# A change to a kernel

A Trainium2 kernel in raw Bass. Each change is traced through the code before it is run; then its result is given, and at the end why.

## The inputs

The reference program's inputs, by name, type and shape:

~~~text
x: float32 [32, 128, 128]
ctx_512: float32 [32, 128, 64]
g_xattn: float32 [1]
g_ffn: float32 [1]
L0_xattn_Wq: float32 [128, 1024]
L0_xattn_Wk: float32 [64, 1024]
L0_xattn_Wv: float32 [64, 1024]
L0_xattn_Wo: float32 [1024, 128]
L0_xattn_bo: float32 [128]
L0_ffn_gate_w: float32 [32, 128]
L0_ffn_gate_bias: float32 [32]
L0_ffn_expert_gate: float32 [32, 64, 128]
L0_ffn_expert_up: float32 [32, 64, 128]
L0_ffn_expert_down: float32 [32, 128, 64]
L0_ffn_shared_gate: float32 [128, 128]
L0_ffn_shared_up: float32 [128, 128]
L0_ffn_shared_down: float32 [128, 128]
~~~

## The kernel

This version passes the check below. Parts that the changes do not touch are left out, as marked.

~~~python
from contextlib import ExitStack
import concourse.bass as bass
from concourse import mybir
F32 = mybir.dt.float32
F32R = mybir.dt.float32r
BF16 = mybir.dt.bfloat16
I32 = mybir.dt.int32
ACT = mybir.ActivationFunctionType
ALU = mybir.AluOpType
AX_X = mybir.AxisListType.X
P = 128
NB = 32
D = 128
HEADS, HD, CD = 16, 64, 64
PAIRS = HEADS // 2
CB = 4
NCH = NB // CB
CT = CB * P
NE, EI = 32, 64
# ... lines 20 to 24 left out
WSTEP = WCOLS // NB
SCALE = float(HD) ** -0.5
# ... lines 27 to 38 left out
SLOTS = 6
# ... lines 40 to 51 left out
LATE = {NB - 2: 3, NB - 1: 12}
NORM_AT = {(8, 1): ((NB - 1, 0),), (9, 1): ((NB - 1, 1),)}
def build(nc, x, ctx_nat, ctx_t, g_xattn, g_ffn, wq_t, wk_t, wv_t, wo, bo, router_t, router_bias, experts, out):
    with ExitStack() as stack:
        def sb(name, shape, dt=F32):
            return stack.enter_context(nc.sbuf_tensor(name, shape, dt))
        def sem(name):
            return stack.enter_context(nc.semaphore(name))
        def raw(ap):
            return ap.bitcast(F32)
        def flat(ap, n):
            return ap.rearrange({3: "p a b -> p (a b)", 4: "p a b c -> p (a b c)"}[n])
        x_sb = sb("x_sb", [P, NB, D])
# ... lines 65 to 72 left out
        wq_pair, wk_diag, wv_diag, wo_pair = (
# ... lines 74 to 80 left out
        a_hi = sb("a_hi", [P, PAIRS, P], F32R)
        a_lo = sb("a_lo", [P, PAIRS, P], F32R)
# ... lines 83 to 92 left out
        mean_var = sb("mean_var", [P, 2, NB, 2])
        mean_var_now = sb("mean_var_now", [P, CB, 2])
        ln_small = sb("ln_small", [P, 8, 2 * CB])
        rstd = sb("rstd", [P, 2, NB])
# ... lines 97 to 115 left out
        tail = slice(WCOLS - 2 * 3 * CD, WCOLS)
        keys_hi, keys_lo = (w[:, tail].rearrange("p (s n) -> p s n", s=2) for w in (w_hi, w_lo))
        spare = sb("spare", [P, 2 * CB * NE])
        silu_low, risen = spare[:, 0:CB * NE], spare[:, CB * NE:2 * CB * NE]
        ln_large = spare[:, 0:8 * NB_SEAM].rearrange("p (k n) -> p k n", k=8)
        top_in_group = silu_low.rearrange("p (b g k) -> p b g k", b=CB, g=GROUPS)
        group_score = sb("group_score", [P, CB, GROUPS + 6])
        group_pick = sb("group_pick", [P, CB, 8])
        group_mask = sb("group_mask", [P, CB, GROUPS])
        masked = sb("masked", [P, CB, NE])
        expert_top = sb("expert_top", [P, CB, 8])
        expert_left = sb("expert_left", [P, CB, NE])
        weight = sb("weight", [P, CB, NE])
        weight_inv = sb("weight_inv", [P, CB])
        weight_rows = sb("weight_rows", [NE, CT])
        wbc = sb("wbc", [P, WBC_SLOTS, 2, CT])
        u_raw = (wbc[:, 0:2, :, :], wbc[:, 2:4, :, :], u_even, u_odd)
        rows_dram = nc.dram_tensor("rows_dram", (NCH, NE, CT), F32, kind="Internal").ap()
        inverse_dram = nc.dram_tensor("inverse_dram", (2, 2, 2 * CT), F32, kind="Internal").ap()
        bank = [stack.enter_context(nc.psum_tensor(f"bank{i}", [P, 512], F32)) for i in range(8)]
        scores_ps, ut_ps, small_ps = bank[0:2], bank[6], bank[7]
        st_ps = (bank[2:4], bank[4:6])
        u_ps = st_ps
        g_ps = (bank[0], bank[1], bank[6], bank[2])
        fold_ps = (bank[0], bank[2])
        xt_ps = bank[6:8]
        early_ps = ((bank[6:8], bank[4:6]), (bank[0:2], bank[4:6]))
        gate_ps, up_ps, route_ps, y_ps, misc_ps = bank[0:2], bank[2:5], bank[5], bank[6], bank[7]
        last_y_ps, last_out_ps = (y_ps[:, 0:CT // 2], route_ps[:, 0:CT // 2]), (misc_ps, gate_ps[1])
        x_in = [sem(f"x_in{n}") for n in range(NCH)]
        wqk_in = [sem("wqk_in0"), sem("wqk_in1")]
        wvo_in, small_in, router_in = sem("wvo_in"), sem("small_in"), sem("router_in")
        keys_in = [sem(f"keys_in{b}") for b in range(CB)]
        raw_in = [sem(f"raw_in{b}") for b in range(CB)]
        wraw_in = [sem("wraw_in0"), sem("wraw_in1")]
        maxrow_in = [sem("maxrow_in0"), sem("maxrow_in1")]
        result_free = sem("result_free")
        zeroed, const_step, const_ready = sem("zeroed"), sem("const_step"), sem("const_ready")
        neg_zeroed, neg_ready = sem("neg_zeroed"), sem("neg_ready")
        tanh_ready, bo_ready = sem("tanh_ready"), sem("bo_ready")
        fold_done, ahi_ready, alo_ready, c_ready = (
            sem("fold_done"), sem("ahi_ready"), sem("alo_ready"), sem("c_ready"))
        ln_step, xn_ready = [sem("ln_step"), sem("ln2_step")], sem("xn_ready")
        rstd_step, means_kept = [sem("rstd_step"), sem("rstd2_step")], sem("means_kept")
        newton_step = sem("newton_step")
        early_step, root_ready = sem("early_step"), sem("root_ready")
        xt_done, xhi_ready, xlo_ready = sem("xt_done"), sem("xhi_ready"), sem("xlo_ready")
        xt_begun, xhi_begun, xlo_begun = sem("xt_begun"), sem("xhi_begun"), sem("xlo_begun")
        g_done, ghi_ready, glo_ready = sem("g_done"), sem("ghi_ready"), sem("glo_ready")
# ... lines 165 to 195 left out
        def pairs_of(h):
            return slice(4 * h, 4 * h + 4)
        def rows(q):
            return slice(q * HD, q * HD + HD)
# ... lines 200 to 207 left out
        def halved(half):
            return slice(half * CT // 2, (half + 1) * CT // 2)
# ... lines 210 to 218 left out
        def rstd_level(seq, eng, which, n, batches, level):
# ... lines 220 to 225 left out
            if level == 0:
# ... lines 227 to 231 left out
                eng.tensor_scalar(w, variance, EPS, -0.5, ALU.add, ALU.mult).then_inc(stepped, 1)
# ... lines 233 to 236 left out
            elif level == 2:
                seq.wait_ge(stepped, base + 3)
                eng.tensor_scalar(first_guess, bits, GUESS_SCALE, None, ALU.mult).then_inc(stepped, 1)
            else:
                guesses = (first_guess, odd_guess, even_guess, rstd[:, which, batches])
                seq.wait_ge(stepped, base + level + 1)
                if newton_op == 0:
                    ins = eng.tensor_tensor(square, guesses[i], guesses[i], ALU.mult)
                elif newton_op == 1:
                    ins = eng.tensor_tensor(product, square, w, ALU.mult)
                elif eng is nc.vector:
                    ins = eng.scalar_tensor_tensor(guesses[i + 1], product, 1.5, guesses[i], ALU.add, ALU.mult)
                else:
                    eng.tensor_scalar(product, product, 1.5, None, ALU.add).then_inc(newton_step, 1)
                    seq.wait_ge(newton_step, i + 1)
                    ins = eng.tensor_tensor(guesses[i + 1], product, guesses[i], ALU.mult)
                ins.then_inc(stepped, 1)
# ... lines 254 to 257 left out
        def _(sp):
# ... lines 259 to 268 left out
            def load_max_row(t, parity, before):
                wait_first(maxt_ready, t + 1)
                wait_first(st_done, 4 * before + 4)
                for q in range(2):
                    sp.dma_start(raw(max_rows[q * HD:q * HD + 1, parity, :, :]),
                                 raw(max_t[q * PAIRS:(q + 1) * PAIRS, parity, :])).then_inc(maxrow_in[parity], 16)
# ... lines 275 to 292 left out
            def load_x(n):
                tiles = slice(CB * n, CB * n + CB)
                sp.dma_start(x_sb[:, tiles, :], x[:, tiles, :]).then_inc(x_in[n], 16)
            load_x(0)
            for h in range(2):
                sp.dma_start(wq_pair[:, pairs_of(h), :], wq_t[:, pairs_of(h), :]).then_inc(wqk_in[h], 16)
                if h == 0:
                    sp.wait_ge(zeroed, 1)
                for q in range(2):
                    load_diag(wk_diag, wk_t, q, pairs_of(h), wqk_in[h])
            load_raw(0, 0)
            sp.wait_ge(zeroed, 2)
            for q in range(2):
                load_diag(wv_diag, wv_t, q, slice(0, PAIRS), wvo_in)
            sp.dma_start(wo_pair, wo).then_inc(wvo_in, 16)
# ... lines 308 to 370 left out
            def load_unit_1():
                for q in range(2):
                    wait_first(norm_ready[q], NB - 2)
# ... lines 374 to 395 left out
            spread_sums(NB - 1, CB - 1)
# ... lines 397 to 400 left out
            store_inverse(NB - 1, (NB - 1) % 2)
            load_group(0, 2)
            for q in range(2):
                spread_inverse(NB - 1, (NB - 1) % 2, q)
# ... lines 405 to 407 left out
            for i in range(2):
                wait_first(result_ready, NCH + i)
                b = CB * (NCH - 1) + i * CB // 2
                sp.dma_start(out[:, b:b + CB // 2, :],
                             result[:, halved(i)].rearrange("p (b d) -> p b d", b=CB // 2)).then_inc(halves_out[i], 16)
# ... lines 413 to 416 left out
        def _(pool):
            nc.gpsimd.memset(wk_diag, 0.0).then_inc(zeroed, 1)
            nc.gpsimd.memset(wv_diag, 0.0).then_inc(zeroed, 1)
            nc.gpsimd.memset(ones_col[:], 1.0).then_inc(const_step, 1)
            nc.gpsimd.memset(ident[:], 0.0).then_inc(const_step, 1)
            nc.gpsimd.memset(raw(max_rows[:]), 0.0).then_inc(const_ready, 1)
# ... lines 423 to 429 left out
            def split_context(b, t, c):
# ... lines 431 to 433 left out
                nc.gpsimd.tensor_tensor(ctx_hi[:, b, :], ctx_raw[:, b, :], ones_col[:].broadcast_to([P, P]), ALU.mult)\
                    .then_inc(ctxhi_ready, 1)
                pool.wait_ge(ctxhi_ready, t + 1)
                nc.gpsimd.tensor_tensor(ctx_lo[:, b, :], ctx_raw[:, b, :], raw(ctx_hi[:, b, :]), ALU.subtract)\
                    .then_inc(ctx_ready, 1)
            def split_keys(b, t, c):
                pool.wait_ge(keys_in[b], 16 * c + 16)
                wait(pool, u_done, 4 * (t - 2) + 4)
                nc.gpsimd.tensor_tensor(keys_hi[:, b % 2, :], ctx_keys[:, b, :], ones_col[:].broadcast_to([P, 3 * CD]),
                                        ALU.mult).then_inc(keyshi_ready, 1)
                pool.wait_ge(keyshi_ready, t + 1 - HALVED_FROM)
                nc.gpsimd.tensor_tensor(keys_lo[:, b % 2, :], ctx_keys[:, b, :], raw(keys_hi[:, b % 2, :]), ALU.subtract)\
                    .then_inc(keyslo_ready, 1)
            def split_weights(slot, t, nth, contexts):
# ... lines 448 to 450 left out
                nc.gpsimd.tensor_tensor(w_hi[:, cols], w_raw[:, slot, :], ones_col[:].broadcast_to([P, WSTEP]),
                                        ALU.mult).then_inc(wsplit_hi, 1)
                pool.wait_ge(wsplit_hi, t + 1)
                nc.gpsimd.tensor_tensor(w_lo[:, cols], w_raw[:, slot, :], raw(w_hi[:, cols]), ALU.subtract)\
# ... lines 455 to 458 left out
                nc.gpsimd.tensor_tensor(tile, tile, bo_gated[:], ALU.add).then_inc(bias_added, 1)
            for b in range(CB):
                split_context(b, b, 0)
            pool.wait_ge(ctx_ready, CB)
            pool.wait_ge(const_ready, 6)
            def x2t_low(c, parity):
                pool.wait_ge(x2hi_ready, c + 1)
                nc.gpsimd.tensor_tensor(x2t_lo[:, parity, :], x2t[:], raw(x2t_hi[:, parity, :]), ALU.subtract)\
                    .then_inc(x2lo_ready, 1)
            def inverse_root(which, n, batches):
                for level in range(GUESS_LEVELS, RSTD_LEVELS):
                    rstd_level(pool, nc.gpsimd, which, n, batches, level)
            def attention(c, first, last):
                for b in range(CB):
                    t = CB * c + b
                    if not first and not last:
                        split_keys(b, t, c)
                    split_weights(b % 2, t, 2 * c + b // 2, NB if last else t + CB)
# ... lines 477 to 486 stand in the diff
                for u in range(UNITS - 2 if last else UNITS):
                    n = UNITS * c + u
                    pool.wait_ge(hidhi_ready, n + 1)
                    wait(pool, down_done, free_of(SLOTS, c, u))
                    nc.gpsimd.tensor_tensor(hid_lo[:, u % SLOTS, :], hid[:, u % HIDS, :], raw(hid_hi[:, u % SLOTS, :]),
                                            ALU.subtract).then_inc(hidlo_ready, 1)
                    if u == 4 and not last:
                        x2t_low(c + 1, 1 - parity)
            in_all_chunks(experts_low)
        @block.scalar
        def _(act):
            def xt_high(i):
                act.wait_ge(xt_done, i + 1)
                wait(act, g_done, 8 * i)
                nc.scalar.activation(xnt_hi[:], ut_ps[:], ACT.Copy).then_inc(xhi_ready, 1)
            def xt_high_half(half):
                act.wait_ge((xt_begun, xt_done)[half], 1)
                nc.scalar.activation(xnt_hi[:, halved(half)], xt_ps[half][:, halved(half)], ACT.Copy)\
                    .then_inc((xhi_begun, xhi_ready)[half], 1)
            def g_high(g, ring, banks=range(4), ps=g_ps):
                for j in banks:
                    act.wait_ge(g_done, 4 * g + j + 1)
                    wait(act, st_done, 8 * g - 8)
                    nc.scalar.activation(g_hi[:, ring, 2 * j:2 * j + 2, :],
                                         ps[j][:].rearrange("p (h n) -> p h n", h=2), ACT.Copy)\
                        .then_inc(ghi_ready, 1)
            def max_out(t, parity, loads_before):
                act.wait_ge(maxt_done, t + 1)
                wait(act, maxrow_in[parity], 32 * loads_before)
                nc.scalar.activation(max_t[:, parity, :], small_ps[0:HEADS, 0:P], ACT.Copy).then_inc(maxt_ready, 1)
            def u_out(t, slot, h, q):
                act.wait_ge(u_done, 4 * t + 2 * h + q + 1)
                if h == 0 and (not isinstance(t, int) or t >= CB):
                    act.wait_ge(norm_ready[q], t - CB + 1)
                held = slice(0, CD + 1 if q == 0 else P)
                nc.scalar.activation(u_raw[slot][held, q, h, :], u_ps[h][q][held, :], ACT.Copy).then_inc(u_ready, 1)
            def x2t_out(c, ps=misc_ps):
                act.wait_ge(xt_done, NCH + c + 1)
                wait(act, x2lo_ready, c)
                nc.scalar.activation(x2t[:], ps[:], ACT.Copy).then_inc(x2t_ready, 1)
            def x2t_high(c, parity):
                act.wait_ge(x2t_ready, c + 1)
                wait(act, up_done, UNITS * (c - 1))
                nc.scalar.activation(x2t_hi[:, parity, :], x2t[:], ACT.Copy).then_inc(x2hi_ready, 1)
            def sigmoid_high(c, ps=route_ps):
                act.wait_ge(logits_done, c + 1)
                nc.scalar.activation(ps[:, 3 * CB * NE:4 * CB * NE], ps[:, 0:CB * NE], ACT.Tanh, scale=0.5).then_inc(sig_ready, 1)
            def sigmoid_low(c, ps=route_ps):
# ... lines 535 to 551 stand in the diff
            act.wait_ge(small_in, 16 * 3)
# ... lines 553 to 561 stand in the diff
                                     early_ps[0][0][i][:].rearrange("p (h n) -> p h n", h=4),
                                     ACT.Copy, scale=tanh_g[:, 0:1]).then_inc(c_ready, 1)
            def exp_of(t, h, q):
                k = 2 * h + q
                act.wait_ge(st_done, 4 * t + k + 1)
                wait(act, u_done, 4 * t + k - 3)
                nc.scalar.activation(probs_t[:, k, :, :], st_ps[h][q][:].rearrange("p (h n) -> p h n", h=4), ACT.Exp)\
                    .then_inc(exp_ready, 1)
            def probs_high(t):
                act.wait_ge(exp_ready, 4 * t + 2)
                wait(act, u_done, 4 * t - 2)
                for q in range(2):
                    nc.scalar.activation(p_hi[q], probs_t[:, q, :, :].rearrange("p h n -> p (h n)"), ACT.Copy)\
                        .then_inc(phi_ready, 1)
            def attention(c, first, last):
                for b in range(CB):
                    t = CB * c + b
                    exp_of(t, 0, 0)
                    exp_of(t, 0, 1)
# ... lines 581 to 588 left out
                    if last and b == 1:
                        x2t_out(0, ut_ps)
# ... lines 591 to 597 left out
                    if last and b == 1:
                        sigmoid_high(0, ut_ps)
                    if b % 2 == 1 and not last:
                        g_high(2 * c + 2 + b // 2, b // 2)
# ... lines 602 to 605 left out
                    if last and b == 1:
                        sigmoid_low(0, ut_ps)
            def weights_out(c, ps=misc_ps):
                act.wait_ge(wt_done, c + 1)
                wait(act, rows_out, 16 * c)
                nc.scalar.activation(weight_rows[:], ps[0:NE, :], ACT.Copy).then_inc(wt_ready, 1)
            in_chunks(act, attention)
            weights_out(0, y_ps)
            def hidden_high(c, u):
                act.wait_ge(hid_ready, UNITS * c + u + 1)
                wait(act, down_done, free_of(SLOTS, c, u))
                nc.scalar.activation(hid_hi[:, u % SLOTS, :], hid[:, u % HIDS, :], ACT.Copy).then_inc(hidhi_ready, 1)
            def y_out(c):
                act.wait_ge(down_done, UNITS * (c + 1))
                nc.scalar.activation(y_t, y_ps[:], ACT.Copy).then_inc(yt_ready, 1)
            def last_y_out(half):
                if half == 0:
# ... lines 623 to 625 left out
                nc.scalar.activation(y_t[:, halved(half)], last_y_ps[half], ACT.Copy).then_inc(yt_ready, 1)
# ... lines 627 to 656 left out
        def _(dve):
# ... lines 658 to 683 left out
            def apply(which, t, batches=range(CB)):
                for b in batches:
                    nc.vector.tensor_scalar(xn[:, b, :], tile_of(t + b),
                                            mean_var[:, which, bass.ds(t + b, 1), 0], rstd[:, which, bass.ds(t + b, 1)],
                                            ALU.subtract, ALU.mult).then_inc(xn_ready, 1)
# ... lines 689 to 696 left out
            def xt_low(i):
                dve.wait_ge(xhi_ready, i + 1)
                nc.vector.tensor_tensor(xnt_lo[:], ut_ps[:], raw(xnt_hi[:]), ALU.subtract).then_inc(xlo_ready, 1)
            def xt_low_half(half):
                dve.wait_ge((xhi_begun, xhi_ready)[half], 1)
                nc.vector.tensor_tensor(xnt_lo[:, halved(half)], xt_ps[half][:, halved(half)], raw(xnt_hi[:, halved(half)]),
                                        ALU.subtract).then_inc((xlo_begun, xlo_ready)[half], 1)
            def g_low(g, ring, banks=range(4), ps=g_ps):
                for j in banks:
                    dve.wait_ge(ghi_ready, 4 * g + j + 1)
                    nc.vector.tensor_tensor(g_lo[:, ring, 2 * j:2 * j + 2, :],
                                            ps[j][:].rearrange("p (h n) -> p h n", h=2),
                                            raw(g_hi[:, ring, 2 * j:2 * j + 2, :]), ALU.subtract)\
                        .then_inc(glo_ready, 1)
# ... lines 711 to 717 left out
            def probs_low(t):
                for q in range(2):
                    dve.wait_ge(phi_ready, 2 * (t - HALVED_FROM) + q + 1)
                    wait(dve, u_done, 4 * (t - 1) + q + 1)
                    nc.vector.tensor_tensor(p_lo[q], probs_t[:, q, :, :].rearrange("p h n -> p (h n)"),
                                            raw(p_hi[q]), ALU.subtract).then_inc(plo_ready, 1)
# ... lines 724 to 727 left out
            def normalise(t, slot, q):
                dve.wait_ge(inverse_in[q], 16 * t + 16)
                wait(dve, attn_done, t - 1)
                nc.vector.tensor_tensor(u_t[rows(q), slot % 2, :, :].rearrange("p i n -> p (i n)"),
                                        u_raw[slot][rows(q), q, :, :].rearrange("p h n -> p (h n)"),
                                        inverse_bc[rows(q), :, :].rearrange("p h n -> p (h n)"), ALU.mult)\
                    .then_inc(norm_ready[q], 1)
            def normalise_half(t, slot, q, h):
                dve.wait_ge(inverse_in[q], 16 * t + 16)
                wait(dve, attn_done, t - 1)
                ins = nc.vector.tensor_tensor(u_t[rows(q), slot % 2, pairs_of(h), :].rearrange("p i n -> p (i n)"),
                                              u_raw[slot][rows(q), q, h, :], inverse_bc[rows(q), h, :], ALU.mult)
                if h == 1:
                    ins.then_inc(norm_ready[q], 1)
# ... lines 742 to 746 left out
            def step(ins):
                ins.then_inc(route_step, 1)
# ... lines 749 to 767 left out
            def sigmoid_high(c):
# ... lines 769 to 773 left out
                step(nc.vector.tensor_scalar(risen, quarter(3), 0.5, 0.5, ALU.mult, ALU.add))
            def sigmoid_low(c):
                so_far(c)
                step(nc.vector.tensor_tensor(quarter(1), silu_low, quarter(1), ALU.mult))
            def sigmoid_rise(c):
                so_far(c)
                step(nc.vector.tensor_tensor(risen, risen, quarter(1), ALU.subtract))
            def sigmoid_risen(c):
                so_far(c)
                step(nc.vector.scalar_tensor_tensor(risen, quarter(0), -1.0, risen, ALU.is_gt, ALU.mult))
# ... lines 784 to 813 left out
            def mask_experts(c):
                so_far(c)
                step(nc.vector.tensor_tensor(
                    flat(masked[:], 3).rearrange("p (b e) -> p b e", e=GE),
                    quarter(3).rearrange("p (b e) -> p b e", e=GE),
                    flat(group_mask[:], 3).unsqueeze(2).broadcast_to([P, CB * GROUPS, GE]), ALU.mult))
# ... lines 820 to 827 left out
            def picked_scores(c):
                so_far(c)
                step(nc.vector.scalar_tensor_tensor(quarter(0), flat(expert_left[:], 3), PICKED,
                                                    quarter(2), ALU.is_equal, ALU.mult))
# ... lines 832 to 840 left out
            def weights_of(c):
# ... lines 842 to 844 left out
                nc.vector.scalar_tensor_tensor(weight[:], by_tile(quarter(0)), ROUTED_SCALING,
                                               weight_inv[:].unsqueeze(2).broadcast_to([P, CB, NE]),
                                               ALU.mult, ALU.mult).then_inc(weight_ready, 1)
# ... lines 848 to 853 left out
                    level(0)
            nc.vector.memset(c_pair[:, 0:4, :], 0.0).then_inc(warm_ready, 1)
            nc.vector.memset(raw(neg_ones[:]), 0.0).then_inc(neg_zeroed, 1)
            dve.wait_ge(neg_zeroed, 1)
            for q in range(2):
                nc.vector.memset(raw(neg_ones[q * HD:q * HD + 1, :]), -1.0).then_inc(neg_ready, 1)
            chunk_stats(0)
            variance = mean_var[:, 0, 0:CB, 1]
            nc.vector.tensor_scalar(early_v, variance, EPS, None, ALU.add).then_inc(early_step, 1)
            nc.vector.tensor_scalar(early_w, variance, EPS, -0.5, ALU.add, ALU.mult).then_inc(early_step, 1)
            dve.wait_ge(root_ready, 1)
            nc.vector.reciprocal(early_guess, early_root).then_inc(early_step, 1)
            dve.wait_ge(early_step, 3)
            nc.vector.tensor_tensor(early_square, early_guess, early_guess, ALU.mult).then_inc(early_step, 1)
            dve.wait_ge(early_step, 4)
            nc.vector.tensor_tensor(early_product, early_square, early_w, ALU.mult).then_inc(early_step, 1)
            dve.wait_ge(early_step, 5)
            nc.vector.scalar_tensor_tensor(rstd[:, 0, 0:CB], early_product, 1.5, early_guess, ALU.add, ALU.mult)\
# ... lines 872 to 889 stand in the diff
            g_low(1, 1, range(4), bank)
            chunk_stats_begin(1)
            for h in range(2):
                for q in range(2):
                    take_max(1, 1, h, q, early_ps[1][h])
            dve.wait_ge(router_in, 32)
            dve.wait_ge(const_ready, 6)
            chunk_stats_end(1)
            def take_maxima(t, parity, h):
                for q in range(2):
                    take_max(t, parity, h, q)
            def first_attention():
                for b in range(CB):
                    take_maxima(b + 2, b % 2, 0)
                    if b == 0:
                        for level in range(GUESS_LEVELS):
                            rstd_level(dve, nc.vector, 0, 1, slice(CB, 2 * CB), level)
                    else:
                        chunk_stats(STATS_AT[b][0])
                    take_maxima(b + 2, b % 2, 1)
                    if b == 0:
                        for level in range(GUESS_LEVELS, RSTD_LEVELS):
                            rstd_level(dve, nc.vector, 0, 1, slice(CB, 2 * CB), level)
# ... lines 913 to 916 left out
                    if b == CB - 1:
                        residual(0)
                        chunk_stats(STATS_AT[b][1])
                        for level in range(GUESS_LEVELS):
                            rstd_level(dve, nc.vector, 0, 2, slice(2 * CB, NB), level)
# ... lines 922 to 925 left out
                    if b % 2 == 1:
                        g_low(2 + b // 2, b // 2)
# ... lines 928 to 931 left out
            def last_attention():
                for b in range(CB):
                    t = NB - CB + b
# ... lines 935 to 937 left out
                    if b == 0:
                        for level in range(GUESS_LEVELS):
                            rstd_level(dve, nc.vector, 1, 0, slice(0, NB_SEAM), level)
# ... lines 941 to 944 left out
                    if b == 0:
                        for level in range(GUESS_LEVELS, RSTD_LEVELS):
                            rstd_level(dve, nc.vector, 1, 0, slice(0, NB_SEAM), level)
# ... lines 948 to 970 left out
                    if b == 1:
                        route_levels[0](0, ut_ps)
# ... lines 973 to 979 left out
            def steady_attention(c):
                for b in range(CB):
# ... lines 982 to 996 left out
                    if b % 2 == 1:
                        normalise_half(t - 2, (b - 2) % CB, 1, 0)
                        g_low(2 * c + 2 + b // 2, b // 2)
# ... lines 1000 to 1006 left out
            residual(NB - 3)
            normalise(NB - 2, CB - 2, 0)
            invert(NB - 1, (NB - 1) % 2)
            normalise(NB - 2, CB - 2, 1)
            def levels_at(c, parity, u, place, first, last):
# ... lines 1012 to 1018 left out
                if c == 1 and place == 1:
                    if u == 1:
                        for b in range(CB):
                            batch_stats(NB - CB + b, b)
                    if u == 2:
                        for b in range(CB):
                            batch_mean(NB - CB + b, b)
                        keep_means(NB - CB)
                    if 3 <= u < 3 + RSTD_LEVELS:
                        rstd_level(dve, nc.vector, 1, 1, slice(NB_SEAM, NB), u - 3)
# ... lines 1029 to 1034 left out
            def result_of(c, half=None):
                cols, batches = slice(0, CT), slice(CB * c, CB * c + CB)
                if half is not None:
                    cols, batches = halved(half), slice(CB * c + half * CB // 2, CB * c + (half + 1) * CB // 2)
                dve.wait_ge(y_done, c + 1 + (half or 0))
                dve.wait_ge(result_free, 16 * c + 16)
                nc.vector.scalar_tensor_tensor(
                    result[:, cols], (misc_ps if half is None else last_out_ps[half])[:, cols], tanh_g[:, 1:2],
                    x_sb[:, batches, :].rearrange("p b d -> p (b d)"), ALU.mult, ALU.add)\
                    .then_inc(result_ready, 1)
            def gate_up(c, u):
# ... lines 1046 to 1048 left out
                if u == 0:
                    wait(dve, hidlo_ready, free_of(HIDS, c, u))
                    nc.vector.tensor_tensor(hid[:, u % HIDS, :], silu_g[:, u % 2, :], up_ps[u % UPS][:], ALU.mult)\
                        .then_inc(hid_ready, 1)
                else:
                    nc.vector.tensor_tensor(up_ps[u % UPS][:], silu_g[:, u % 2, :], up_ps[u % UPS][:], ALU.mult)\
                        .then_inc(gated_ready, 1)
            def weigh_hidden(c, u):
# ... lines 1057 to 1063 left out
                nc.vector.tensor_tensor(hid[:, u % HIDS, :], up_ps[u % UPS][:], wbc[:, group % WBC_SLOTS, i, :],
                                        ALU.mult).then_inc(hid_ready, 1)
# ... lines 1066 to 1081 left out
            for u in (UNITS - 2, UNITS - 1):
                dve.wait_ge(hidhi_ready, UNITS * (NCH - 1) + u + 1)
                nc.vector.tensor_tensor(hid_lo[:, u % SLOTS, :], hid[:, u % HIDS, :], raw(hid_hi[:, u % SLOTS, :]),
                                        ALU.subtract).then_inc(last_lo_ready, 1)
# ... lines 1086 to 1088 left out
        def _(pe):
# ... lines 1090 to 1092 left out
                nc.tensor.matmul(ps, wl, xh, start=False, stop=False)
                return nc.tensor.matmul(ps, wh, xl, start=False, stop=stop)
            def transpose_norm(n, ps):
                pe.wait_ge(xn_ready, CB * n + CB)
                for i in range(CB):
                    ins = nc.tensor.transpose(ps[:, i * P:(i + 1) * P], xn[:, i, :], ident[:])
                ins.then_inc(xt_done, 1)
            def transpose_half(half):
                pe.wait_ge(xn_ready, 2 * half + 2)
                for i in range(2 * half, 2 * half + 2):
                    ins = nc.tensor.transpose(xt_ps[half][:, i * P:(i + 1) * P], xn[:, i, :], ident[:])
                ins.then_inc((xt_begun, xt_done)[half], 1)
            def g_project(ring, chunk, bank_free, banks=range(4), ps=bank):
                if bank_free is None:
                    pe.wait_ge(xlo_begun, 1)
                else:
                    pe.wait_ge(xlo_ready, chunk + 1)
                for j in banks:
# ... lines 1111 to 1118 stand in the diff
                        ins = split_product(ps[j][:, i * 2 * P:(i + 1) * 2 * P],
                                            (a_hi[:, p, :], a_lo[:, p, :]), (xnt_hi[:, cols], xnt_lo[:, cols]))
                    ins.then_inc(g_done, 1)
            def max_scores(t, b, nth, h, ps=scores_ps):
                pe.wait_ge(ghi_ready, 4 * nth + 2 * h + 2)
                if ps is scores_ps:
                    if b % 2 == 0 and h == 0:
                        pe.wait_ge(glo_ready, 4 * nth + 2)
                    wait(pe, max_ready, 4 * t - 2 if h == 0 and isinstance(t, int) and t == 2 else 4 * t + 2 * h)
                pe.wait_ge(ctx_ready, t + 1)
                cols = slice((b % 2) * P, (b % 2 + 1) * P)
                for i in range(4):
                    for q in range(2):
                        ins = nc.tensor.matmul(ps[q][:, i * P:(i + 1) * P],
                                               g_hi[rows(q), (b // 2) % 2, 4 * h + i, cols], ctx_hi[rows(q), b % CB, :],
                                               start=True, stop=True)
                        if i == 3:
                            ins.then_inc(smax_done, 1)
# ... lines 1137 to 1141 left out
            def scores(t, b, nth, h, loads, projections):
                if h == 0:
                    pe.wait_ge(maxrow_in[b % 2], 32 * loads)
                    pe.wait_ge(glo_ready, 4 * (nth if projections is None else projections - 1) + 4)
                wait(pe, u_ready, 4 * t + 2 * h - 2)
                cols = slice((b % 2) * P, (b % 2 + 1) * P)
# ... lines 1148 to 1159 left out
            def weigh_halves(t, b, q):
# ... lines 1161 to 1163 left out
                cols = slice(0, CD + 1) if q == 0 else slice(CD, 3 * CD)
# ... lines 1165 to 1174 left out
                keys = ctx_keys[:, b, 0:CD + 1] if q == 0 else ctx_keys[:, b, CD:3 * CD]
                nc.tensor.matmul(u_ps[h][q][0:CD + 1 if q == 0 else P, :], keys,
                                 probs_t[:, k, :, :].rearrange("p i n -> p (i n)"), start=True, stop=True).then_inc(u_done, 1)
            def route(c, ps):
                pe.wait_ge(x2t_ready, c + 1)
                for i in range(CB):
                    ins = nc.tensor.matmul(ps[:, i * NE:(i + 1) * NE], x2t[:, i * P:(i + 1) * P], router_w[:],
                                           start=True, stop=True)
                ins.then_inc(logits_done, 1)
            def transpose_weights(c, ps):
                pe.wait_ge(weight_ready, c + 1)
                for i in range(CB):
                    ins = nc.tensor.transpose(ps[0:NE, i * P:(i + 1) * P], weight[:, i, :], ident[:])
                ins.then_inc(wt_done, 1)
            def project_out(t, parity, maxima, ps=small_ps[:, D:2 * D]):
                for q in range(2):
                    pe.wait_ge(norm_ready[q], t + 1)
                pe.wait_ge(maxt_ready, maxima)
                for p in range(PAIRS):
                    ins = nc.tensor.matmul(ps, u_t[:, parity, p, :], c_pair[:, p, :], start=p == 0, stop=p == PAIRS - 1)
                ins.then_inc(attn_done, 1)
            def fold(left, right, i, ps):
                for j in range(4):
                    p = 4 * i + j
                    ins = nc.tensor.matmul(ps[:, j * P:(j + 1) * P], left[:, p, :], right[:, p, :], start=True, stop=True)
                ins.then_inc(fold_done, 1)
            def keep_busy(products, weights, ps):
                for _ in range(products):
                    nc.tensor.matmul(ps[:], weights[:, 0, :], weights[:, 0:4, :], start=True, stop=True)
            pe.wait_ge(warm_ready, 1)
            keep_busy(WARM_UP, c_pair, small_ps)
            pe.wait_ge(wqk_in[0], 16 * 3)
            fold(wq_pair, wk_diag, 0, fold_ps[0])
            pe.wait_ge(const_ready, 6)
# ... lines 1209 to 1222 stand in the diff
            fold(wv_diag, wo_pair, 1, early_ps[0][0][1])
            pe.wait_ge(glo_ready, 4 + 2)
            max_scores(1, 1, 0, 0, early_ps[1][0])
            max_scores(1, 1, 0, 1, early_ps[1][1])
            def attention(c, first, last):
                for b in range(CB):
                    t = CB * c + b
                    nth = 2 * c + b // 2
                    projections = {0: 2 * c + 2, 2: None if last else 2 * c + 3}.get(b)
                    if first and b == 0:
                        scores(0, 0, 0, 0, 1, projections)
                        max_scores(2, 2, 1, 0)
                        pe.wait_ge(c_ready, 2)
                        transpose_max(1, 1)
                        scores(0, 0, 0, 1, 1, None)
                        max_scores(2, 2, 1, 1)
                    else:
                        if not (last and b >= 2):
                            max_scores(t + 2, b + 2, nth + 1, 0)
                        scores(t, b, nth, 0, nth + 1, projections)
# ... lines 1243 to 1249 stand in the diff
                        transpose_norm(c + 2, scores_ps[1])
# ... lines 1251 to 1256 stand in the diff
                        else:
                            weigh_halves(t, b, q)
                    if not (last and b >= 2):
                        transpose_max(t + 2, b % 2)
                    if last and b == 1:
                        route(0, ut_ps)
                    if b % 2 == 1 and not last:
                        g_project(b // 2, c + 1, ((max_ready, 4 * (t + 2) + 3), (u_ready, 4 * t)), range(4), g_ps)
                    for q in range(2):
                        weigh(t, b, 1, q, c + 1)
            pe.wait_ge(neg_ready, 2)
            in_chunks(pe, attention)
# ... lines 1269 to 1275 stand in the diff
            x2_halves = [(x2t_hi[:, i, :], x2t_lo[:, i, :]) for i in range(2)]
            def down(c, u):
                n = UNITS * c + u
                if n >= UNITS * NCH - 2:
                    pe.wait_ge(last_lo_ready, n - (UNITS * NCH - 3))
                else:
                    pe.wait_ge(hidlo_ready, n + 1)
                if u == 0:
                    wait(pe, yt_ready, c)
                halves_of = [(slice(0, CT), y_ps[:])]
                if c == NCH - 1:
                    halves_of = [(halved(i), last_y_ps[i]) for i in range(2)]
                for i, (cols, ps) in enumerate(halves_of):
                    ins = split_product(ps, weight_halves(2, u), (hid_hi[:, u % SLOTS, cols], hid_lo[:, u % SLOTS, cols]),
                                        start=u == 0, stop=u == UNITS - 1)
                    if n == UNITS * NCH - 1 and i == 0:
                        ins.then_inc(last_half_done, 1)
                ins.then_inc(down_done, 1)
            def transpose_y(c, half=None):
                pe.wait_ge(yt_ready, c + 1 + (half or 0))
                ps = misc_ps if half is None else last_out_ps[half]
                for i in range(CB) if half is None else range(half * CB // 2, (half + 1) * CB // 2):
                    ins = nc.tensor.transpose(ps[:, i * P:(i + 1) * P], y_t[:, i * P:(i + 1) * P], ident[:])
                ins.then_inc(y_done, 1)
            def experts_of(c, parity, first, last):
                for u in range(UNITS):
                    if u == 0:
# ... lines 1303 to 1308 stand in the diff
                    split_product(up_ps[u % UPS][:], weight_halves(1, u), x2_halves[parity]).then_inc(up_done, 1)
                    if first and u == LAG:
                        pe.wait_ge(wt_ready, 1)
                    if u >= LAG:
                        if not (last and u >= UNITS + LAG - LAST_LAG):
                            down(c, u - LAG)
                    elif not first:
                        down(c - 1, UNITS - LAG + u)
                    if u == 0 and first:
                        pe.wait_ge(x2t_ready, 2)
                    for t, at in LATE.items():
                        if first and u == at - 1:
                            pe.wait_ge(x2_ready, t)
                            project_out(t, t % 2, NB, misc_ps[:, 0:D])
                    if u == UNITS - 1 and c + 2 < NCH:
                        pe.wait_ge(wt_ready, c + 2)
                        transpose_norm(NCH + c + 2, misc_ps)
                    if routed_at(c, u, 1):
                        pe.wait_ge(weight_ready, c + 1)
                        if first:
                            pe.wait_ge(u_ready, 4 * NB)
# ... lines 1330 to 1336 left out
                    if u == WEIGHTS_AT and not last:
                        if first:
                            pe.wait_ge(x2_ready, NB)
# ... lines 1340 to 1342 left out
            pe.wait_ge(wsplit_ready, NB)
# ... lines 1344 to 1348 left out
def kernel(x, ctx_512, g_xattn, g_ffn, L0_xattn_Wq, L0_xattn_Wk, L0_xattn_Wv, L0_xattn_Wo, L0_xattn_bo,
# ... lines 1350 to 1365 left out
    arrays = {
        "x": lay(np.asarray(x).transpose(1, 0, 2)), "ctx_nat": lay(ctx.transpose(1, 0, 2)), "ctx_t": lay(np.tile(ctx.reshape(NB * P, CD).T, (2, 1))),
# ... lines 1368 to 1373 left out
    ins = [nc.dram_tensor(n, a.shape, F32, kind="ExternalInput").ap() for n, a in arrays.items()]
    out = nc.dram_tensor("out", (P, NB, D), F32, kind="ExternalOutput").ap()
    build(nc, *ins, out)
    r = run_bass_kernel_spmd(nc, [arrays], core_ids=[0])
    return lay(np.asarray(r.results[0]["out"]).transpose(1, 0, 2))
~~~

## The check

Each version is built for the chip and then run in the instruction-level simulator with its race detector on. The run must end, and the outputs must be finite and agree with the reference within bounds. A version can fail by a data race, a semaphore race, a deadlock, NaN or inf, wrong values, a read of memory that it has not written, or a refusal by the build. The simulator fills memory that was never written with NaN and refuses most reads of bytes that still belong to an earlier tile.

## Change 1, to the kernel above

~~~diff
--- before.py
+++ after.py
@@ -477,10 +477,10 @@
                     add_bias(t, c)
                     if last and b == 2:
                         x2t_low(0, 0)
+                    if first and b == CB - 1:
+                        inverse_root(0, 2, slice(2 * CB, NB))
                     if not last:
                         split_context(b, t + CB, c + 1)
-                if first:
-                    inverse_root(0, 2, slice(2 * CB, NB))
             pool.wait_ge(bo_ready, 1)
             in_chunks(pool, attention)
             def experts_low(c, parity, first, last):
@@ -535,17 +535,18 @@
                 act.wait_ge(route_step, steps_before(c) + 1)
                 nc.scalar.activation(silu_low, ps[:, CB * NE:2 * CB * NE], ACT.Silu if c > 0 else ACT.Exp)\
                     .then_inc(sig_ready, 1)
-            def a_high(i):
-                act.wait_ge(fold_done, i + 1)
-                half = slice(4 * i, 4 * i + 4)
-                nc.scalar.activation(a_hi[:, half, :], fold_ps[i][:].rearrange("p (h n) -> p h n", h=4), ACT.Copy,
+            def a_high(j):
+                act.wait_ge(fold_done, j // 2 + 1)
+                nc.scalar.activation(a_hi[:, 2 * j:2 * j + 2, :],
+                                     fold_ps[j // 2][:, halved(j % 2)].rearrange("p (h n) -> p h n", h=2), ACT.Copy,
                                      scale=SCALE).then_inc(ahi_ready, 1)
             act.wait_ge(early_step, 1)
             nc.scalar.activation(early_root, early_v, ACT.Sqrt).then_inc(root_ready, 1)
             nc.scalar.activation(tanh_g[:], early_v[:, 0:2], ACT.Tanh)
             a_high(0)
             xt_high_half(0)
-            a_high(1)
+            for j in range(1, 4):
+                a_high(j)
             g_high(0, 0, range(2), bank)
             xt_high_half(1)
             g_high(0, 0, range(2, 4), bank)
@@ -553,9 +554,9 @@
             nc.scalar.activation(tanh_g[:], gates[:], ACT.Tanh).then_inc(tanh_ready, 1)
             act.wait_ge(tanh_ready, 1)
             nc.scalar.activation(bo_gated[:], bo_bc[:], ACT.Copy, scale=tanh_g[:, 0:1]).then_inc(bo_ready, 1)
-            g_high(1, 1, range(3), bank)
+            g_high(1, 1, range(2), bank)
             max_out(0, 0, 0)
-            g_high(1, 1, range(3, 4), bank)
+            g_high(1, 1, range(2, 4), bank)
             for i in range(2):
                 act.wait_ge(fold_done, i + 3)
                 nc.scalar.activation(c_pair[:, 4 * i:4 * i + 4, :],
@@ -872,18 +873,20 @@
                 .then_inc(rstd_step[0], RSTD_STEPS)
             dve.wait_ge(rstd_step[0], RSTD_STEPS)
             apply(0, 0, range(2))
-            def a_low(i):
-                dve.wait_ge(ahi_ready, i + 1)
-                half = slice(4 * i, 4 * i + 4)
-                nc.vector.scalar_tensor_tensor(a_lo[:, half, :], fold_ps[i][:].rearrange("p (h n) -> p h n", h=4), SCALE,
-                                               raw(a_hi[:, half, :]), ALU.mult, ALU.subtract).then_inc(alo_ready, 1)
+            def a_low(j):
+                dve.wait_ge(ahi_ready, j + 1)
+                nc.vector.scalar_tensor_tensor(a_lo[:, 2 * j:2 * j + 2, :],
+                                               fold_ps[j // 2][:, halved(j % 2)].rearrange("p (h n) -> p h n", h=2), SCALE,
+                                               raw(a_hi[:, 2 * j:2 * j + 2, :]), ALU.mult, ALU.subtract)\
+                    .then_inc(alo_ready, 1)
             a_low(0)
             xt_low_half(0)
+            for j in range(1, 4):
+                a_low(j)
             apply(0, 0, range(2, 4))
-            a_low(1)
-            g_low(0, 0, range(2), bank)
+            g_low(0, 0, range(1), bank)
             xt_low_half(1)
-            g_low(0, 0, range(2, 4), bank)
+            g_low(0, 0, range(1, 4), bank)
             for h in range(2):
                 for q in range(2):
                     take_max(0, 0, h, q, early_ps[0][h])
@@ -1111,8 +1114,7 @@
                     if bank_free is not None:
                         s, value = bank_free[j // 2]
                         wait(pe, s, value + j % 2)
-                    if j % 2 == 0:
-                        pe.wait_ge(alo_ready, j // 2 + 1)
+                    pe.wait_ge(alo_ready, j + 1)
                     for i in range(2):
                         p = 2 * j + i
                         cols = slice(ring * 2 * P, (ring + 1) * 2 * P)
@@ -1209,14 +1211,15 @@
             transpose_half(0)
             pe.wait_ge(wqk_in[1], 16 * 3)
             fold(wq_pair, wk_diag, 1, fold_ps[1])
-            g_project(0, 0, None, range(2))
+            g_project(0, 0, None, range(3))
             transpose_half(1)
-            g_project(0, 0, None, range(2, 4))
+            g_project(0, 0, None, range(3, 4))
             pe.wait_ge(xlo_ready, 1)
             max_scores(0, 0, 0, 0, early_ps[0][0])
             max_scores(0, 0, 0, 1, early_ps[0][1])
-            g_project(1, 0, ((glo_ready, 1), (glo_ready, 3)))
+            g_project(1, 0, ((glo_ready, 1), (glo_ready, 3)), range(3))
             transpose_max(0, 0)
+            g_project(1, 0, ((glo_ready, 1), (glo_ready, 3)), range(3, 4))
             pe.wait_ge(wvo_in, 16 * 3)
             fold(wv_diag, wo_pair, 0, early_ps[0][0][0])
             pe.wait_ge(maxt_ready, 1)
@@ -1243,7 +1246,7 @@
                         scores(t, b, nth, 1, nth + 1, None)
                         if not (last and b >= 2):
                             max_scores(t + 2, b + 2, nth + 1, 1)
-                    if b == 1:
+                    if b == 1 and (first or last):
                         transpose_norm(c + 1, ut_ps)
                     if last and b == CB - 1:
                         pe.wait_ge(max_ready, 4 * NB)
@@ -1251,6 +1254,8 @@
                         pe.wait_ge(x2_ready, t - 3)
                     if not (first and b < 3):
                         project_out(t - 3, (b + 1) % 2, t + 1 if last and b == CB - 1 else t + 2)
+                    if b == 1 and not first and not last:
+                        transpose_norm(c + 1, ut_ps)
                     for q in range(2):
                         if first or last:
                             weigh(t, b, 0, q, c + 1)
@@ -1269,7 +1274,6 @@
             pe.wait_ge(u_ready, 4 * NB - 2)
             pe.wait_ge(x2_ready, NB - 3)
             project_out(NB - 3, (NB - 3) % 2, NB)
-            transpose_weights(0, y_ps)
             def weight_halves(kind, u):
                 cols = slice(kind * FW + u * P, kind * FW + (u + 1) * P)
                 return w_hi[:, cols], w_lo[:, cols]
@@ -1303,6 +1307,8 @@
                         pe.wait_ge(x2lo_ready, c + 1)
                     wait(pe, silu_ready, free_of(2, c, u))
                     split_product(gate_ps[u % 2][:], weight_halves(0, u), x2_halves[parity]).then_inc(gate_done, 1)
+                    if first and u == 0:
+                        transpose_weights(0, y_ps)
                     if first and u == 2:
                         pe.wait_ge(u_ready, 4 * NB)
                     wait(pe, hid_ready, free_of(UPS, c, u))
~~~

### Trace

1. Hunks in order.
- Pool: `inverse_root(0, 2, ...)` moves inside the b loop, ahead of the last `split_context` of the first chunk (`rstd_step`, `newton_step`).
- ACT: `a_high` takes j = 0..3, two pairs each, from half of a fold bank, with four increments of `ahi_ready`; `a_high(1..3)` follow `xt_high_half(0)`.
- ACT: `g_high(1, 1, ...)` is split 2 + 2 around `max_out(0, 0, 0)`.
- DVE: `a_low` takes four pieces (`alo_ready`); pieces 1..3 move before `apply(0, 0, range(2, 4))`; `g_low` is split 1 + 3.
- PE: `g_project` waits `alo_ready >= j + 1` for every j.
- PE: projections are regrouped 3 + 1, in the second ring with `transpose_max(0, 0)` between.
- PE: the steady `transpose_norm(c + 1, ut_ps)` moves after `project_out`.
- PE: `transpose_weights(0, y_ps)` moves after the first gate product.

2. Pool move. In the first chunk at b = 3, `inverse_root` now holds the queue before `split_context(3, 7, 1)`. It waits for steps that DVE takes at b = 3, after `residual(0)`. Could DVE or PE need context 7 first? `max_scores(t + 2, ...)` waits `ctx_ready >= t + 1` on its own argument, so at t = 3 it asks for context 5, giving `ctx_ready >= 6`. Context 7 is asked for at t = 5, in the next chunk. The printed lines show no cycle.

3. Shapes of the pieces. `halved(j % 2)` is columns 0:256 or 256:512, since CT = 512. It is rearranged to [P, 2, 128] and matches `a_hi[:, 2*j:2*j+2, :]`. `fold(…, i, …)` writes pair 4i + j at columns 128j, so piece 0 is pairs 0, 1; piece 1 is pairs 2, 3; and pieces 2, 3 come from `fold_ps[1]`. The `fold_done` waits are 1, 1, 2, 2. Data selection is right, and each DVE instruction has a single PSUM tensor input, as the Trainium skill's PSUM page requires.

4. Does each projection get its weights? `g_project` for bank j uses pairs 2j and 2j + 1, exactly piece j. `alo_ready >= j + 1` covers piece j on the in-order DVE queue, and `a_low(j)` itself waits `ahi_ready >= j + 1`. The read-after-write side closes.

5. The old wait also protected the banks. Which banks does `g_project(0, 0, None, range(3))` write? The default is `ps=bank`, so j = 0, 1, 2 go to bank[0], bank[1], bank[2]. `fold_ps = (bank[0], bank[2])`. Before, `alo_ready >= 1` meant that the whole of bank[0] had been read by `a_high(0)` and `a_low(0)`. Now it means only that columns 0:256 of bank[0] were read.

6. Run j = 0 on PE. The waits are `xlo_begun >= 1`, no bank_free since it is None, and `alo_ready >= 1`. With i = 0 it writes bank[0] columns 0:256; with i = 1 it writes columns 256:512. Both have start=True at first by the printed default of `split_product`'s use (its first lines are left out); in any case they are writes to those columns.

7. Who still needs bank[0] columns 256:512? `a_high(1)` on ACT reads `fold_ps[0][:, halved(1)]`, and `a_low(1)` on DVE reads it again.
- ACT order: `a_high(0)`, `xt_high_half(0)`, `a_high(1)`.
- DVE order: `a_low(0)`, `xt_low_half(0)`, `a_low(1)`.
- `xt_low_half(0)` raises `xlo_begun` to 1, and `a_low(0)` raises `alo_ready` to 1. Both precede `a_low(1)`. So PE's two waits are met with `a_low(1)` not yet run.

8. Could an earlier PE wait order them? Before this call PE waits `xn_ready >= 2` in `transpose_half(0)`, then `wqk_in[1] >= 48`, then folds into bank[2]. None follows `a_high(1)` or `a_low(1)`: `wqk_in[1]` is raised by loads, and `xn_ready` by `apply(0, 0, range(2))` ahead of `a_low(0)`. No wait beyond the quoted ones stands inside `g_project`. `xlo_begun` implies `xhi_begun`, which is raised before `a_high(1)` on ACT. So nothing orders the write after either read.

9. The consequence is a write-after-read race in bank[0] on the same bytes, and a bank conflict as well. The Trainium skill's PSUM page says a TensorE write with a VectorE or ScalarE access on one bank and quadrant raises an error and is not arbitrated. `a_low(1)` stands behind `xt_low_half(0)` in DVE order, so it is still ahead in time when PE is released by `xt_low_half(0)`; the overlap is the usual schedule unless the `wqk_in[1]` load is very late.

10. j = 2 repeats the shape. It writes all of bank[2] after `alo_ready >= 3`, while `a_low(3)` reads bank[2] columns 256:512 and is only counted at 4. `a_high(3)` is not the open one if the DVE read is, but `a_low(2)` waits only for `ahi_ready >= 3`, so `a_high(3)` is open too.

11. Deadlock check over the prologue. PE's j = 0..2 needs `alo_ready` 3; DVE runs pieces 1..3 without needing a projection, and ACT's `a_high(1..3)` needs only fold 1, already issued. `transpose_half(1)` waits `xn_ready >= 4`, given by `apply` after the pieces. DVE's `g_low(0, 0, range(1))` needs `ghi_ready` 1 from bank[0]'s projection, issued earlier. `xt_low_half(1)` needs `xhi_ready`, which ACT gives after `g_high` of banks 0, 1. No cycle arises.

12. Second ring: j = 0..2 need `glo_ready` 1, 2, 3, then `transpose_max(0, 0)`, then j = 3 needs 4. ACT does banks 0, 1, then `max_out` on `maxt_done` 1, which PE reaches without `ghi_ready` of bank 2. This closes.

13. `transpose_weights(0, y_ps)` after the gate: `down` into y_ps starts at u = LAG behind `wt_ready >= 1`, which follows the transposes' read by `weights_out`. The steady `transpose_norm` move keeps its `xn_ready` wait; some neighbouring lines are left out, so nothing is claimed there.

14. Weighing: the bank[0] overlap is the first fault met in time, with a second in bank[2]. Wrong values could follow from it, but the race detector would report the unordered accesses first. Forecast: a data race in the prologue between `g_project` j = 0 and `a_high(1)` / `a_low(1)`.

Verdict before the run: it fails with a data race (chance of passing: 4 in 100).

### Result

The version failed with a data race.

~~~text
PsumBankConflict: PSUM bank conflict (core 0): DVE READ(bank0) and the earlier Activation READ(bank0) both use PSUM bank 0, partitions 0-31, and nothing orders them: the earlier instruction is Activation instruction #5 and engine DVE is only synchronized with Activation instructions through #3.
Prior Instruction I-1617 : ACT Activation wait:S[fold_done]>=1 out=[dt.float32r@a_hi_set+256:[[1024, 128], [1, 256]]] in=[dt.float32@bank0_set+256:[[512, 128], [1, 256]], 0, 0.125, 0] func=ActivationFunctionType.Copy  update:S[ahi_ready]++1
Current Instruction I-3101 : DVE TensorScalarPtr wait:S[ahi_ready]>=1 out=[dt.float32r@a_lo_set:[[1024, 128], [1, 256]]] in=[dt.float32@bank0_set:[[512, 128], [1, 256]], 0.125, dt.float32@a_hi_set:[[1024, 128], [1, 256]]] op0=AluOpType.mult reverse0=False op1=AluOpType.subtract reverse1=False apply_transpose=False is_tensor_scalar_addr=False is_scalar_tensor_tensor=True is_tensor_tensor_scan=False negate_second_output=False  update:S[alo_ready]++1
~~~

## Trying a fix

The message pairs two reads of bank 0. The prior, Activation #5, reads `bank0_set+256` into `a_hi_set+256` after `fold_done>=1`: that is `a_high(1)`. The current DVE read of `bank0_set` is `a_low(0)`, and its `ahi_ready>=1` covers Activation only through #3, `a_high(0)`. Change 1's `halved(j % 2)` put two pieces in each fold bank, so `a_low(0)` may run beside `a_high(1)`; `a_low(2)` and `a_high(3)` share bank 2 likewise. Trace steps 5 to 10 found only the PE writes over those banks. A repair must give each piece a bank of its own, free until its reads end. Banks 4 and 5 are, until `max_scores(0, 0, 0, 1, ...)`. Further waits would cure it too, but hold back the early projections that the change wants.

~~~diff
--- before.py
+++ after.py
@@ -138,5 +138,5 @@
         u_ps = st_ps
         g_ps = (bank[0], bank[1], bank[6], bank[2])
-        fold_ps = (bank[0], bank[2])
+        fold_ps = (bank[0], bank[4], bank[2], bank[5])
         xt_ps = bank[6:8]
         early_ps = ((bank[6:8], bank[4:6]), (bank[0:2], bank[4:6]))
@@ -539,5 +539,5 @@
                 act.wait_ge(fold_done, j // 2 + 1)
                 nc.scalar.activation(a_hi[:, 2 * j:2 * j + 2, :],
-                                     fold_ps[j // 2][:, halved(j % 2)].rearrange("p (h n) -> p h n", h=2), ACT.Copy,
+                                     fold_ps[j][:, halved(j % 2)].rearrange("p (h n) -> p h n", h=2), ACT.Copy,
                                      scale=SCALE).then_inc(ahi_ready, 1)
             act.wait_ge(early_step, 1)
@@ -877,5 +877,5 @@
                 dve.wait_ge(ahi_ready, j + 1)
                 nc.vector.scalar_tensor_tensor(a_lo[:, 2 * j:2 * j + 2, :],
-                                               fold_ps[j // 2][:, halved(j % 2)].rearrange("p (h n) -> p h n", h=2), SCALE,
+                                               fold_ps[j][:, halved(j % 2)].rearrange("p (h n) -> p h n", h=2), SCALE,
                                                raw(a_hi[:, 2 * j:2 * j + 2, :]), ALU.mult, ALU.subtract)\
                     .then_inc(alo_ready, 1)
@@ -1199,5 +1199,6 @@
                 for j in range(4):
                     p = 4 * i + j
-                    ins = nc.tensor.matmul(ps[:, j * P:(j + 1) * P], left[:, p, :], right[:, p, :], start=True, stop=True)
+                    ins = nc.tensor.matmul(ps[j // 2][:, j * P:(j + 1) * P], left[:, p, :], right[:, p, :],
+                                           start=True, stop=True)
                 ins.then_inc(fold_done, 1)
             def keep_busy(products, weights, ps):
@@ -1207,9 +1208,9 @@
             keep_busy(WARM_UP, c_pair, small_ps)
             pe.wait_ge(wqk_in[0], 16 * 3)
-            fold(wq_pair, wk_diag, 0, fold_ps[0])
+            fold(wq_pair, wk_diag, 0, fold_ps[0:2])
             pe.wait_ge(const_ready, 6)
             transpose_half(0)
             pe.wait_ge(wqk_in[1], 16 * 3)
-            fold(wq_pair, wk_diag, 1, fold_ps[1])
+            fold(wq_pair, wk_diag, 1, fold_ps[2:4])
             g_project(0, 0, None, range(3))
             transpose_half(1)
@@ -1222,7 +1223,7 @@
             g_project(1, 0, ((glo_ready, 1), (glo_ready, 3)), range(3, 4))
             pe.wait_ge(wvo_in, 16 * 3)
-            fold(wv_diag, wo_pair, 0, early_ps[0][0][0])
+            fold(wv_diag, wo_pair, 0, (early_ps[0][0][0], early_ps[0][0][0]))
             pe.wait_ge(maxt_ready, 1)
-            fold(wv_diag, wo_pair, 1, early_ps[0][0][1])
+            fold(wv_diag, wo_pair, 1, (early_ps[0][0][1], early_ps[0][0][1]))
             pe.wait_ge(glo_ready, 4 + 2)
             max_scores(1, 1, 0, 0, early_ps[1][0])
~~~

Pieces 0 to 3 now lie in banks 0, 4, 2 and 5, so `a_low(j)` never shares a bank with `a_high(j + 1)`. Projection j = 0 overwrites bank 0 after `alo_ready >= 1`, j = 2 bank 2 after 3, and `max_scores` reaches banks 4 and 5 after 4. The fold counts and the total of eight banks stay as they were. The remaining risk is a second fault in the moved `transpose_norm`, `inverse_root` or `transpose_weights`, where neighbouring lines are left out. Chance of passing: 82 in 100.

The patched version passed the check.

The run confirms that the build and the simulator accept the patched version; it was not run on a chip. The patch cures the fault: no piece shares a bank with the next, and no wait is added. It keeps the whole change and gives up only banks 4 and 5 for the prologue's pieces. The try's "must" is too strong: later waits in `a_low` and `g_project` could mend it too, at the cost of the early release. No run tested a moved hunk alone.

## Why change 1 failed

The rule that decides is bank by quadrant, not address. The Trainium skill's PSUM page states it, reads against reads included.

In the kernel above, ACT read each fold bank in one instruction and `a_low(i)` waited for it; the next ACT read of a fold, `a_high(1)`, was of the other fold bank.

A chip would be harmed if the reads overlap: the page measured the ScalarE and VectorE read pair raising `PSUM_COLLISION` and mostly returning wrong data.

The trace in hindsight. The verdict, a data race, was right, but the reported pair is not the forecast one: the trace missed the read against read. Steps 5 to 9 decided it with a second fault, PE writing bank[0] after `alo_ready >= 1`. The code supports that fault, though no run reported it. The patched version lacks it: projections 0 and 2 write banks whose one piece has been read by then, and projections 1 and 3 write banks that hold no piece.

Step 14 is false: "the bank[0] overlap is the first fault met in time"; the read by `a_low(0)` was reported, and its release precedes projection 0. Step 6 is false where it speaks of "the printed default of `split_product`'s use"; no default is printed. Step 9's "usual schedule" is a guess. Step 10 contradicts itself: "`a_high(3)` is not the open one if the DVE read is" is false, since both reads are open, as the end of that sentence says. The patched version keeps the other hunks, and its passing run settles steps 2, 11, 12 and 13 for the simulator.

To carry over. When a copy out of PSUM is split into pieces that two engines read in turn, check each engine's piece j against every piece of the other's that nothing orders with it, such as piece j + 1, by bank and quadrant, reads included; disjoint columns of one bank in one quadrant need a wait or separate banks.
